# A change to a kernel

A Trainium2 kernel in raw Bass. Each change is traced through the code before it is run; then its result is given, and at the end why.

## The inputs

From the reference program:

~~~python
kernel_name = 'mk_prb_d2_jaxref_r8_26be14'
~~~

The reference program's inputs, by name, type and shape:

~~~text
L0_attn_x: float32 [32, 256, 128]
L0_attn_Wq: float32 [128, 128]
L0_attn_bq: float32 [128]
L0_attn_Wk: float32 [128, 128]
L0_attn_bk: float32 [128]
L0_attn_Wv: float32 [128, 128]
L0_attn_bv: float32 [128]
L0_attn_Wo: float32 [128, 128]
L0_attn_bo: float32 [128]
L0_ffn_gate_w: float32 [8, 128]
L0_ffn_wg: float32 [8, 128, 176]
L0_ffn_wu: float32 [8, 128, 176]
L0_ffn_wd: float32 [8, 176, 128]
L0_ffn_swg: float32 [128, 352]
L0_ffn_swu: float32 [128, 352]
L0_ffn_swd: float32 [352, 128]
L1_attn_Wq: float32 [128, 128]
L1_attn_bq: float32 [128]
L1_attn_Wk: float32 [128, 128]
L1_attn_bk: float32 [128]
L1_attn_Wv: float32 [128, 128]
L1_attn_bv: float32 [128]
L1_attn_Wu: float32 [128, 128]
L1_attn_bu: float32 [128]
L1_attn_Wo: float32 [128, 128]
L1_attn_bo: float32 [128]
L1_attn_scale: float32 [128]
L1_ffn_w_router: float32 [8, 128]
L1_ffn_w1: float32 [8, 128, 512]
L1_ffn_b1: float32 [8, 512]
L1_ffn_w2: float32 [8, 512, 128]
L1_ffn_b2: float32 [8, 128]
~~~

## The kernel

This version passes the check below. Parts that the changes do not touch are left out, as marked.

~~~python
import itertools
from contextlib import ExitStack
import concourse.bass as bass
import numpy as np
from concourse import mybir
from concourse.alu_op_type import AluOpType as ALU
F32 = mybir.dt.float32
I32 = mybir.dt.int32
BF16 = mybir.dt.bfloat16
F32R = mybir.dt.float32r
ACT = mybir.ActivationFunctionType
AX = mybir.AxisListType.X
P = 128
B, S, C = 32, 256, 128
TOK = B * S
NT = TOK // P
GT = 4
NG = NT // GT
ST = 16
NS = NT // ST
GPS = ST // GT
E = 8
K = 2
SLOTS = 256
HALF = SLOTS // P
SUB = 2 * HALF
NHALVES = (K * TOK - E) // SLOTS + E
NTILES = (NHALVES + 1) // 2
# ... lines 29 to 36 left out
H1, D1 = 8, 16
HEADS32 = 32 // D1
ROWTILES = P // 32
F0 = 176
F0P = 192
F0T = F0 - P
# ... lines 43 to 47 left out
NARROW = 32
# ... lines 49 to 56 left out
STATS = ({0: (0, 1, 2, 3), 1: (4, 5), 2: (6, 7), 3: (8, 9), 4: (10,), 5: (11,), 6: (12,), 7: (13, 14), 8: (15,)},
         {n - 5: (n,) for n in range(8, 16)})
COLUMNS = ({s + 1: g for s, g in STATS[0].items()},
           {1: (0, 1, 2, 3), 2: (4, 5), 3: (6, 7), **{n - 4: (n,) for n in range(8, 16)}})
LOGITS = ({s + (2 if s else 1): g for s, g in STATS[0].items()},
          {1: (0, 1, 2, 3), 3: (4, 5), 4: (6, 7), **{n - 3: (n,) for n in range(8, 16)}})
# ... lines 63 to 76 left out
LEAD = 2
STEPS0 = NG + LEAD + 2
STEPS1 = NG + LEAD + 3
NSTAGE, NIN, NOUT, NJOIN, NSIDE = 4, 4, 4, 3, 6
# ... lines 81 to 89 left out
LAST_ADD = {2 * g + 11: g for g in range(13)}
# ... lines 91 to 96 stand in the diff
    return sum(len(g) for s, g in LOGITS[layer].items() if s < step)
# ... lines 98 to 104 stand in the diff
    p = np.arange(P)
    blocks = {
        "ident": np.eye(P),
        "before": p[:, None] < p[None, :],
        "causal": 0.5 * (p[:, None] <= p[None, :]),
# ... lines 110 to 115 stand in the diff
        "number": p[:, None],
        "twice": 2 * (np.arange(NT)[None, :] * P + p[:, None]),
    }
    at, cols = {}, 0
# ... lines 120 to 122 left out
    return np.concatenate([b.astype(np.float32) for b in blocks.values()], axis=1), at
# ... lines 124 to 128 left out
        self.e, self.sem, self.n = engine, sem, 0
# ... lines 130 to 133 left out
def build(nc, t, out):
    const_np, at = constants()
    with ExitStack() as ctx:
        pe, dve, act, pool, sp = nc.tensor, nc.vector, nc.scalar, nc.gpsimd, nc.sync
        def sb(name, shape, dt=F32):
            return ctx.enter_context(nc.sbuf_tensor(name, shape, dt))
        def sem(name):
            return ctx.enter_context(nc.semaphore(name))
# ... lines 142 to 147 left out
        place_of_xT = sb("place_of_xT", [P, NT * P + 16])
# ... lines 149 to 162 stand in the diff
        rstd = sb("rstd", [P, NT])
# ... lines 164 to 168 left out
        logit = [sb(f"logit{i}", [P, ST, E]) for i in range(2)]
# ... lines 170 to 176 left out
        before = [sb(f"before{i}", [P, NG, 8 + E]) for i in range(2)]
# ... lines 178 to 183 left out
        starts_i = [sb(f"starts_i{n}", [P, E], I32) for n in range(2)]
# ... lines 185 to 191 stand in the diff
        ident = const("ident")
        wo1s = w_attn1[:, 4 * C:5 * C]
# ... lines 194 to 207 left out
        a0 = plan_of("a0")
# ... lines 209 to 213 left out
        v0 = [a0(f"v{i}", [P, 512]) for i in range(2)]
        kvT0 = [a0(f"kvT{i}", [P, 2 * P]) for i in range(2)]
        mix0 = [a0(f"mix{i}", [P, 2 * C]) for i in range(2)]
# ... lines 217 to 223 stand in the diff
        w0_hi = a0("w_hi", [P, SPLIT0], F32R)
        w0 = a0("w", [P, W_LAYER0])
        w0_lo = nc.alloc_sbuf_tensor_at("a0_w_lo", [P, SPLIT0], F32R, offset=a0.at[0] - 4 * W_LAYER0)
        a1 = plan_of("a1")
        rows1 = [a1(f"rows{i}", [P, ST, ROW]) for i in range(1, NS)]
        k1 = a1("k", [P, 512])
        a1("gap", [P, NSTAGE * 2 * W0COLS + NIN * SUB * ROW - (NS - 1) * ST * ROW - 512])
        q1 = [a1(f"q{i}", [P, 512]) for i in range(2)]
        e1 = [a1(f"e{i}", [P, 512]) for i in range(2)]
        sq1 = a1("sq", [P, 512])
        uo1 = [a1(f"uo{i}", [P, 512]) for i in range(2)]
        u1 = [a1(f"u{1 - i}", [P, 512]) for i in range(2)][::-1]
        kh1 = [[a1(f"kh{i}{s}", [P, 512]) for s in range(HEADS32)] for i in range(2)]
        th1 = [a1(f"th{i}", [P, 512]) for i in range(2)]
        ktok1 = a1("ktok", [P, 2 * P])
        kv1 = [a1(f"kv{i}", [P, 2 * P]) for i in range(2)]
        en1 = [[a1(f"en{half}{i}", [P, 1024]) for i in range(2)] for half in range(2)]
# ... lines 241 to 243 left out
        x_hi = [ex(f"x_hi{i}", [P, 512], F32R) for i in range(2)]
        x_lo = [ex(f"x_lo{i}", [P, 512], F32R) for i in range(2)]
        tile_out = [ex(f"tile_out{i}", [P, SUB, C]) for i in range(NOUT)]
        w_hi = [ex(f"w_hi{i}", [P, 2, 512], F32R) for i in range(2)]
        hid = [[ex(f"hid{i}{c}", [P, 512]) for c in range(NC1)] for i in range(2)]
        gate_s = [ex(f"gate_s{i}", [P, 512]) for i in range(2)]
        b2o = ex("b2o", [P, 2, C])
# ... lines 251 to 255 left out
        stage = (stage0, stage1)
        w_lo = [[nc.alloc_sbuf_tensor_at(f"ex_w_lo{layer}{i}", [P, 2, (W0COLS, W1COLS)[layer]], F32R, offset=a)
                 for i, a in enumerate(places)] for layer, places in enumerate(stage_at)]
        pair = [ctx.enter_context(nc.psum_tensor(f"pair{i}", [P, 1024], F32)) for i in range(4)]
        bank = [pair[i // 2][:, 512 * (i % 2):512 * (i % 2 + 1)] for i in range(8)]
        x_dma = [sem(f"x_dma{g}") for g in range(NG)]
        const_dma, small_dma, out_dma = sem("const_dma"), sem("small_dma"), sem("out_dma")
        weight0_dma, weight1_dma = sem("weight0_dma"), sem("weight1_dma")
        w0_hi_here, w0_lo_here, xT_hi_here, xT_lo_here = sem("w0_hi_here"), sem("w0_lo_here"), sem("xT_hi_here"), sem("xT_lo_here")
        consts1_made = sem("consts1_made")
        dummy_dma, padding_dma, tails_dma = sem("dummy_dma"), sem("padding_dma"), sem("tails_dma")
        dve_own, act_own, pool_own = sem("dve_own"), sem("act_own"), sem("pool_own")
# ... lines 268 to 273 stand in the diff
        table_made, table_done = sem("table_made"), sem("table_done")
        send_dma = [sem(f"send_dma{i}") for i in range(NS)]
        q0_done, kv0_done, q0_exp, k0_exp, v0_ready = sem("q0_done"), sem("kv0_done"), sem("q0_exp"), sem("k0_exp"), sem("v0_ready")
        q0_ready, k0_ready, state0_done, kvT0_ready = sem("q0_ready"), sem("k0_ready"), sem("state0_done"), sem("kvT0_ready")
        mix0_done, mix0_ready, y0_done, x_att = sem("mix0_done"), sem("mix0_ready"), sem("y0_done"), sem("x_att")
        sg_done, su_done, sh_tanh, sh_s_ready, sh_ready = sem("sg_done"), sem("su_done"), sem("sh_tanh"), sem("sh_s_ready"), sem("sh_ready")
        in_dma = [sem(f"in_dma{i}") for i in range(NIN)]
        stage_dma = [sem(f"stage_dma{i}") for i in range(NSTAGE)]
        ret_dma = [sem(f"ret_dma{i}") for i in range(NOUT)]
        w_hi_here, w_lo_here, x_hi_here, x_lo_here = sem("w_hi_here"), sem("w_lo_here"), sem("x_hi_here"), sem("x_lo_here")
        xt_done, up_done, act_done, hid_ready = sem("xt_done"), sem("up_done"), sem("act_done"), sem("hid_ready")
        down_done, side_ready, out_ready = sem("down_done"), sem("side_ready"), sem("out_ready")
        joined_dma = [sem(f"joined_dma{i}") for i in range(NJOIN)]
# ... lines 287 to 293 stand in the diff
        y1_done, x_new, inv_ready = sem("y1_done"), sem("x_new"), sem("inv_ready")
# ... lines 295 to 301 left out
        def xTg(g):
            return xT[:, GT * g:GT * g + GT, :]
        def flat(ap):
            return ap.rearrange("p a b -> p (a b)")
# ... lines 306 to 312 stand in the diff
            for j in range(i - NOUT + 1, i + 1):
# ... lines 314 to 364 left out
        def tensor_program():
# ... lines 366 to 371 left out
            def logits(layer, groups, b, first=0):
                pe.wait_ge(xT_ready, layer * NG + groups[-1] + 1)
# ... lines 374 to 379 stand in the diff
                pe.matmul(bank[b][:, ST * E:2 * ST * E], ones_bf[:], flat(choice_bf[:]), start=True, stop=True).then_inc(ranks_done, 1)
            def tile_table(layer, b):
                pe.wait_ge(table_made, layer + 1)
                pe.matmul(bank[b][:, 0:160], ones[:], flat(spread[:]), start=True, stop=True).then_inc(table_done, 1)
            def bias_by_token(b, a, n):
                pe.matmul(blocks(bank[b], n), ones_r[:, 0:P], bias[:, a:a + n].unsqueeze(1).to_broadcast([P, 512 // n, n]),
                          start=True, stop=False, skip_group_check=True)
            def bias_by_feature(b, a):
                pe.matmul(bank[b], bias[:, a:a + C], ones_r[:], start=True, stop=False)
# ... lines 389 to 393 left out
            def queries0(g):
# ... lines 395 to 401 stand in the diff
                if g + LEAD > TABLE[0]:
# ... lines 403 to 460 left out
            def columns0(step, k):
                groups = COLUMNS[0].get(step, ())
# ... lines 463 to 470 stand in the diff
            pe.wait_ge(const_dma, 16)
            for n in range(GPS):
# ... lines 473 to 480 left out
            for step in range(LEAD, STEPS0):
                g, e = step - LEAD, step - LEAD - 1
# ... lines 483 to 497 stand in the diff
                    tile_table(0, 0)
                if new:
                    shared_gate(g, 1)
                    keys_values0(g, 1)
# ... lines 502 to 507 stand in the diff
                    shared_up(g, 2)
# ... lines 509 to 514 left out
            def rows_to_columns(layer, n, b):
                i = layer * NTILES + n
# ... lines 517 to 527 stand in the diff
                    pe.matmul(o[:, of_half], wh, x_lo[i % 2][:, of_half], start=False, stop=False)
                    m = pe.matmul(o[:, of_half], wl, x_hi[i % 2][:, of_half], start=False, stop=True)
                return m
            def banks_of_up0(n):
                if n == 0:
                    pe.wait_ge(q0_ready, NG)
# ... lines 534 to 546 left out
            def down0(n):
                if n >= 1:
                    pe.wait_ge(out_ready, n)
# ... lines 550 to 556 stand in the diff
                m.then_inc(down_done, 1)
            def up1(n, c):
                i = NTILES + n
                if c == 0:
                    pe.wait_ge(w_lo_here, i + 1)
                    pe.wait_ge(x_lo_here, i + 1)
                if n >= 1:
                    pe.wait_ge(act_done, 2 * NTILES + NC1 * (n - 1) + c + 1)
                product(bank[c], i, c * P).then_inc(up_done, 1)
            def down1(n):
                i = NTILES + n
                b = 5 + n % 2
# ... lines 569 to 575 stand in the diff
                m.then_inc(down_done, 1)
            def next_layer(n):
                if n in EX_COLUMNS or n in (EX_LOGITS, EX_RANKS):
                    pe.wait_ge(x_lo_here, min(n + 2, NTILES))
# ... lines 580 to 601 left out
            def q_of(g):
# ... lines 603 to 629 stand in the diff
            def state1(g):
# ... lines 631 to 641 stand in the diff
                if i == 0:
# ... lines 643 to 665 left out
            def gather(e, s):
# ... lines 667 to 669 left out
                for tile in range(GT):
# ... lines 671 to 684 stand in the diff
                    m = pe.matmul(bank[2][:, i * C:(i + 1) * C], uo1[y % 2][:, i * P:(i + 1) * P], wo1s, start=True, stop=True)
                m.then_inc(y1_done, 1)
            pe.wait_ge(out_ready, NTILES)
            pe.wait_ge(consts1_made, 1)
            for step in range(LEAD, STEPS1):
                g, e, y = step - LEAD, step - LEAD - 1, step - LEAD - 2
                new, old, last = 0 <= g < NG, 0 <= e < NG, 0 <= y < NG
                if new:
                    q_of(g)
# ... lines 694 to 704 stand in the diff
                if step in RANKS[1]:
                    ranks(1, RANKS[1][step], ranks_bank(1, step))
                if step == TABLE[1]:
# ... lines 708 to 713 stand in the diff
                    u_of(g)
                    if last:
# ... lines 716 to 735 stand in the diff
                        pe.wait_ge(kv1_ready, g + 1)
                    pe.wait_ge(tot_here, y + 1)
# ... lines 738 to 750 left out
        def vector_program():
# ... lines 752 to 879 left out
            def biases(a, b):
                own(dve.tensor_copy(bias[:, a:b], bias_raw[:, a:b]))
                own(dve.tensor_tensor(bias_raw[:, a:b], bias_raw[:, a:b], bias[:, a:b].bitcast(F32), ALU.subtract))
                own(dve.tensor_scalar(bias_raw[:, a:b], bias_raw[:, a:b], const("row")[:, 1:2], None, ALU.mult))
                return dve.scalar_tensor_tensor(bias[:, a:b], bias[:, a:b].bitcast(F32), const("row")[:, 0:1], bias_raw[:, a:b], ALU.mult, ALU.add)
            def constants_once():
                dve.wait_ge(const_dma, 16)
                dve.wait_ge(small_dma, NSMALL * 16)
                dve.tensor_copy(before_bf[:], const("before"))
# ... lines 889 to 894 stand in the diff
                dve.wait_ge(w0_hi_here, 1)
                dve.tensor_scalar(w0[:, SD0:], w0[:, SD0:], 0.5, None, ALU.mult)
                dve.tensor_tensor(w0_lo[:], w0[:, 0:SPLIT0], w0_hi[:].bitcast(F32), ALU.subtract).then_inc(w0_lo_here, 1)
# ... lines 898 to 904 stand in the diff
            def queries0(g):
# ... lines 906 to 908 left out
                dve.scalar_tensor_tensor(q0[g % 2][:], bank[0], bq0p1[:], q0e[:], ALU.add, ALU.max).then_inc(q0_ready, 1)
            def keys0(g, h):
                src = blocks(bank[1 + h], 2 * C)
# ... lines 912 to 973 left out
            def split_weights(layer, n):
# ... lines 975 to 985 stand in the diff
                other, gate1, gate2, gate = (gate_t[i % NSIDE][:, k, :, :] for k in range(4))
                mine = tile_first[layer][:, 2 * n:2 * n + 2].unsqueeze(2).to_broadcast([P, 2, HALF])
# ... lines 988 to 994 left out
                dve.tensor_tensor(gate, gate1, gate2, ALU.add)
                dve.scalar_tensor_tensor(address[i % NSIDE][:], other, 0.0, r[:, :, :, TOK2], ALU.not_equal, ALU.add).then_inc(side_ready, 1)
# ... lines 997 to 1008 stand in the diff
                by_half = o[:].rearrange("p (h s) c -> p h s c", h=2)
                b2 = stage[1][i % NSTAGE][:, :, F1 + NC1 * C + NC1:F1 + NC1 * C + NC1 + C]
                gate = gate_t[i % NSIDE][:, 3, :, :].rearrange("p h s -> p (h s)")
# ... lines 1012 to 1020 stand in the diff
# ... lines 1021 to 1028 left out
            for n in range(NTILES + 1):
# ... lines 1030 to 1040 left out
                for g in EX_SHIFT.get(n, ()):
# ... lines 1042 to 1057 stand in the diff
                dve.wait_ge(u1_tanh, g + 1)
                if g == 1:
                    results_back(dve, NTILES - 1)
                dve.scalar_tensor_tensor(u1[g % 2][:], th1[1][:], 1.0, bank[1], ALU.add, ALU.mult).then_inc(u1_ready, 1)
# ... lines 1062 to 1065 left out
            def mask_energies(e, s):
# ... lines 1067 to 1070 left out
                dve.tensor_tensor(blocks(en1[0][i % 2][:]), blocks(pair[2][:]),
                                  const("causal").unsqueeze(1).to_broadcast([P, 8, P]), ALU.mult).then_inc(en_dve, 1)
            def gated(e):
                dve.wait_ge(av_done, 2 * (e + 1))
# ... lines 1075 to 1083 stand in the diff
                own(dve.tensor_scalar(r[:, 2, :], r[:, 1, :], float(C) ** -0.5, RMS_EPS, ALU.mult, ALU.add))
# ... lines 1085 to 1092 left out
            for step in range(LEAD, STEPS1):
                g, e, y, x = (step - LEAD - i for i in range(4))
                new, old, last = 0 <= g < NG, 0 <= e < NG, 0 <= y < NG
# ... lines 1096 to 1108 stand in the diff
                    values1(g)
# ... lines 1110 to 1142 left out
        def scalar_program():
# ... lines 1144 to 1157 left out
            def columns(layer, g, b):
                act.wait_ge(tr_done, layer * NG + g + 1)
                act.activation(flat(xTg(g)), bank[b], ACT.Copy).then_inc(xT_ready, 1)
            def keep_logits(layer, step):
                groups, b = LOGITS[layer][step], logits_bank(layer, step)
                s, a, n = groups[0] // GPS, GT * (groups[0] % GPS), GT * len(groups)
# ... lines 1164 to 1170 stand in the diff
            def queries0(g):
                act.wait_ge(q0_done, g + 1)
                if g >= 1:
                    act.wait_ge(q0_ready, g)
                own(act.activation(q0e[:], bank[0], ACT.Relu, bias=bq0neg[:], scale=-1.0))
                act.activation(q0e[:], q0e[:], ACT.Exp, scale=-1.0).then_inc(q0_exp, 1)
            def keys0(g, h):
                src = blocks(bank[1 + h], 2 * C)
# ... lines 1179 to 1213 left out
            for step in range(LEAD, STEPS0):
                g, e = step - LEAD, step - LEAD - 1
                new, old = 0 <= g < NG, 0 <= e < NG
# ... lines 1217 to 1222 stand in the diff
                    keep_logits(0, step)
                if len(groups) > 0:
# ... lines 1225 to 1243 left out
            def split_weights(layer, n):
                i = layer * NTILES + n
                u = (2 * F0P, F1)[layer]
# ... lines 1247 to 1271 stand in the diff
            def weigh0(i):
                if i >= NOUT:
# ... lines 1274 to 1280 stand in the diff
            split_weights(0, 0)
# ... lines 1282 to 1304 left out
            def minus_exp(done, g, b, e, ready, said):
# ... lines 1306 to 1319 stand in the diff
                if g >= 1:
                    act.wait_ge(ready, g)
                act.activation(th[:], bank[b], ACT.Tanh, scale=0.5).then_inc(said, 1)
            def keys_by_token(g):
# ... lines 1324 to 1330 stand in the diff
                if i >= 2:
                    act.wait_ge(av_done, i - 1)
                act.activation(en1[1][i % 2][:], pair[3][:], ACT.Copy, scale=0.5).then_inc(en_copied, 1)
            def squares(e):
                act.wait_ge(uo_ready, e + 1)
# ... lines 1336 to 1362 stand in the diff
                    columns(1, n, 1 - k)
                s, names = ROUTE[1].get(step, NO_ROUTE)
# ... lines 1365 to 1468 left out
def kernel(**inputs):
# ... lines 1470 to 1480 left out
    b1 = i["L1_ffn_b1"].reshape(E, NC1, P).transpose(0, 2, 1)
# ... lines 1482 to 1494 stand in the diff
        "w_attn1": np.concatenate([i[f"L1_attn_W{n}"].T for n in "qkvuo"], axis=1),
        "bo1": np.broadcast_to(i["L1_attn_bo"][None, :], (P, C)),
# ... lines 1497 to 1509 left out
~~~

## The check

Each version is built for the chip and then run in the instruction-level simulator with its race detector on. The run must end, and the outputs must be finite and agree with the reference within bounds. A version can fail by a data race, a semaphore race, a deadlock, NaN or inf, wrong values, a read of memory that it has not written, or a refusal by the build. The simulator fills memory that was never written with NaN and refuses most reads of bytes that still belong to an earlier tile.

## Change 1, to the kernel above

~~~diff
--- before.py
+++ after.py
@@ -91,6 +91,8 @@
 LAST_STORE = {2 * g + 13: g for g in range(12)}
 def last_tile(g):
     return min(2 * g + 5, NTILES - 1)
+def halves(n):
+    return 1 if n % NTILES == NTILES - 1 and NHALVES % 2 else 2
 def columns_before(layer, step):
     return sum(len(g) for s, g in COLUMNS[layer].items() if s < step)
 def logits_before(layer, step):
@@ -98,7 +100,11 @@
 def ranks_before(layer, step):
     return sum(s < step for s in RANKS[layer])
 def logits_bank(layer, step):
-    return (4, 6)[layer] if step == 1 else 0
+    return (4, 6)[layer] if step == 1 else (6, 2)[layer]
+def has_sums(layer, step):
+    return step > 1 and (step in LOGITS[layer] or layer == 1 and LEAD + 2 <= step < NG + LEAD + 2)
+def sums_upto(layer, step):
+    return sum(has_sums(m, n) for m in range(layer + 1) for n in range(STEPS1) if m < layer or n <= step)
 def ranks_bank(layer, step):
     return 0 if layer == 0 else 6 if step == 1 else 3
 def constants():
@@ -110,6 +116,7 @@
         "heads0": p[:, None] // D0 == p[None, :] // D0,
         "heads1": 0.5 * (p[:, None] // D1 == p[None, :] // D1),
         "head_of_32": (p[:, None] // D1) % HEADS32 == np.arange(HEADS32)[None, :],
+        "minus_head": -1 * ((p[:, None] // D1) % HEADS32 == np.arange(HEADS32)[None, :]),
         "row": p[:, None] == np.arange(2)[None, :],
         "first": np.broadcast_to(E - np.arange(E), (P, E)),
         "regions": np.broadcast_to(np.arange(E) * REGION, (P, E)),
@@ -149,14 +156,16 @@
         consts = sb("consts", [P, const_np.shape[1]])
         w_attn1 = sb("w_attn1", [P, 5 * C])
         gates = sb("gates", [P, 2, C])
-        cols = sb("cols", [P, 2])
+        cols = sb("cols", [P, 4])
         bo1 = sb("bo1", [P, C])
         ones_bf = sb("ones_bf", [P, P], BF16)
         ones = sb("ones", [P, P])
         before_bf = sb("before_bf", [P, P], BF16)
         bq0p1 = sb("bq0p1", [P, 1])
         bq0neg = sb("bq0neg", [P, 1])
-        bias = sb("bias", [P, 7 * C], F32R)
+        bqk1p1 = sb("bqk1p1", [P, 2])
+        bqk1neg = sb("bqk1neg", [P, 2])
+        bias = sb("bias", [P, 5 * C], F32R)
         ones_r = sb("ones_r", [P, 512], F32R)
         stats_t = sb("stats_t", [P, NT, 6])
         moments = sb("moments", [P, NT, 2])
@@ -185,7 +194,8 @@
         rms = sb("rms", [P, 2, 4, GT])
         gate_t = [sb(f"gate_t{i}", [P, 4, 2, HALF]) for i in range(NSIDE)]
         address = [sb(f"address{i}", [P, 2, HALF], I32) for i in range(NSIDE)]
-        v_heads = [sb(f"v_heads{i}", [P, HEADS32, GT, C]) for i in range(2)]
+        sums_t = sb("sums_t", [P, 3 * P])
+        v_heads = [sb(f"v_heads{i}", [P, GT, ROWTILES, HEADS32 + 1, D1]) for i in range(2)]
         def const(name):
             a, n = at[name]
             return consts[:, a:a + n]
@@ -217,7 +227,7 @@
         sh_s = [a0(f"sh_s{i}", [P, 512]) for i in range(3)]
         sh_h = [[a0(f"sh_h{i}{c}", [P, 512]) for c in range(3)] for i in range(2)]
         pads = a0("pads", [P, E, HALF, ROW])
-        bias_raw = a0("bias_raw", [P, 7 * C])
+        bias_raw = a0("bias_raw", [P, 5 * C])
         pad_addresses = a0("pad_addresses", [P, NPAD, HALF])
         xT_hi = [a0(f"xT_hi{i}", [P, 512], F32R) for i in range(2)]
         xT_lo = [a0(f"xT_lo{i}", [P, 512], F32R) for i in range(2)]
@@ -268,6 +278,7 @@
         consts_made, pads_made = sem("consts_made"), sem("pads_made")
         var_ready, rstd_ready, shift_ready, rows_ready = sem("var_ready"), sem("rstd_ready"), sem("shift_ready"), sem("rows_ready")
         tr_done, xT_ready = sem("tr_done"), sem("xT_ready")
+        sums_done, sums_here = sem("sums_done"), sem("sums_here")
         logits_done, logits_here, chosen, shifted = sem("logits_done"), sem("logits_here"), sem("chosen"), sem("shifted")
         exps_here, ranks_done, ranks_read = sem("exps_here"), sem("ranks_done"), sem("ranks_read")
         placed, planned = sem("placed"), sem("planned")
@@ -287,7 +298,7 @@
         x_joined = sem("x_joined")
         q1_done, k1_done, v1_done, u1_done = sem("q1_done"), sem("k1_done"), sem("v1_done"), sem("u1_done")
         q1_exp, k1_exp, v1_tanh, u1_tanh = sem("q1_exp"), sem("k1_exp"), sem("v1_tanh"), sem("u1_tanh")
-        q1_ready, k1_ready, v1_ready, u1_ready, kh1_ready = sem("q1_ready"), sem("k1_ready"), sem("v1_ready"), sem("u1_ready"), sem("kh1_ready")
+        q1_max, k1_max, q1_ready, v1_ready, u1_ready, kh1_ready = sem("q1_max"), sem("k1_max"), sem("q1_ready"), sem("v1_ready"), sem("u1_ready"), sem("kh1_ready")
         kt_done, ktok_ready, state1_done, kv1_ready = sem("kt_done"), sem("ktok_ready"), sem("state1_done"), sem("kv1_ready")
         en_done, en_copied, en_pool, en_dve, av_done = sem("en_done"), sem("en_copied"), sem("en_pool"), sem("en_dve"), sem("av_done")
         uo_ready, sq_ready, ss_done, tot_here, root_here = sem("uo_ready"), sem("sq_ready"), sem("ss_done"), sem("tot_here"), sem("root_here")
@@ -306,7 +317,7 @@
         def blocks(ap, b=P):
             return ap.rearrange("p (a b) -> p a b", b=b)
         def returns(i):
-            return HALF if i % NTILES == NTILES - 1 and NHALVES % 2 else SUB
+            return HALF * halves(i)
         def returned(i):
             return 16 * sum(returns(j) for j in range(i % NOUT, i + 1, NOUT))
         def results_back(engine, i):
@@ -374,6 +385,20 @@
                 for i, (g, j) in enumerate(itertools.product(groups, range(GT)), GT * first):
                     m = pe.matmul(bank[b][:, E * i:E * i + NARROW], xTg(g)[:, j, :], gates[:, layer, 0:NARROW], start=True, stop=True)
                 m.then_inc(logits_done, len(groups))
+            def by_columns(b, c, w, x):
+                for j in range(GT):
+                    m = pe.matmul(bank[b][NARROW * j:NARROW * (j + 1), c:c + P], w, x[:, j * P:(j + 1) * P], start=True, stop=True)
+                return m
+            def logits_by_columns(layer, step, c):
+                groups = LOGITS[layer][step]
+                pe.wait_ge(xT_ready, layer * NG + groups[-1] + 1)
+                for k, g in enumerate(groups):
+                    m = by_columns(logits_bank(layer, step), c + k * P, gates[:, layer, 0:NARROW], flat(xTg(g)))
+                return m
+            def sums_to_rows(b, c, n):
+                for k in range(n):
+                    m = pe.transpose(bank[b][:, c + k * P:c + (k + 1) * P], sums_t[:, c + k * P:c + (k + 1) * P], ident)
+                return m
             def ranks(layer, s, b):
                 pe.wait_ge(chosen, layer * NS + s + 1)
                 pe.matmul(bank[b][:, 0:ST * E], before_bf[:], flat(choice_bf[:]), start=True, stop=True)
@@ -395,7 +420,6 @@
                 pe.wait_ge(xT_lo_here, g + 1)
                 pe.wait_ge(xT_ready, columns_before(0, g + LEAD))
                 if g >= 1:
-                    pe.wait_ge(logits_here, logits_before(0, g + LEAD))
                     pe.wait_ge(q0_ready, g)
                 if ranks_before(0, g + LEAD):
                     pe.wait_ge(ranks_read, ranks_before(0, g + LEAD))
@@ -463,8 +487,6 @@
                 if k < len(groups):
                     pe.wait_ge(q0_ready, step - LEAD + 1)
                     pe.wait_ge(xT_ready, groups[k])
-                    if logits_before(0, step + 1) > GPS:
-                        pe.wait_ge(logits_here, logits_before(0, step + 1))
                     if ranks_before(0, step + 1):
                         pe.wait_ge(ranks_read, ranks_before(0, step + 1))
                     transposes(0, groups[k], 0)
@@ -483,15 +505,19 @@
                 new, old = 0 <= g < NG, 0 <= e < NG
                 if new:
                     queries0(g)
+                if has_sums(0, step):
+                    if e >= 1:
+                        pe.wait_ge(mix0_ready, e)
+                    logits_by_columns(0, step, 0).then_inc(sums_done, 1)
+                if new:
                     shared_gate(g, 0)
                     shared_up(g, 0)
                     keys_values0(g, 0)
-                if step in LOGITS[0]:
-                    pe.wait_ge(q0_ready, g + 1)
-                    logits(0, LOGITS[0][step], logits_bank(0, step))
+                if has_sums(0, step):
+                    pe.wait_ge(sums_here, sums_upto(0, step))
+                    sums_to_rows(6, 0, len(LOGITS[0][step])).then_inc(logits_done, len(LOGITS[0][step]))
                 if step in RANKS[0]:
                     pe.wait_ge(q0_ready, g + 1)
-                    pe.wait_ge(logits_here, logits_before(0, step + 1))
                     ranks(0, RANKS[0][step], ranks_bank(0, step))
                 if step == TABLE[0]:
                     pe.wait_ge(q0_ready, g + 1)
@@ -502,6 +528,8 @@
                     columns0(step, 0)
                     shared_up(g, 1)
                 if old:
+                    if has_sums(0, step):
+                        pe.wait_ge(logits_here, logits_before(0, step + 1))
                     state0(e)
                 if new:
                     shared_gate(g, 2)
@@ -517,11 +545,11 @@
                 if n >= 1:
                     pe.wait_ge(x_lo_here, i)
                 pe.wait_ge(in_dma[i % NIN], 32 * (i // NIN + 1))
-                for s in range(SUB):
+                for s in range(HALF * halves(n)):
                     m = pe.transpose(bank[b][:, s * P:(s + 1) * P], tile_in[i % NIN][:, s, 0:C], ident)
                 m.then_inc(xt_done, 1)
             def product(o, i, c0):
-                for h in range(2):
+                for h in range(halves(i)):
                     wh, wl = w_hi[i % 2][:, h, c0:c0 + P], w_lo[i // NTILES][i % NSTAGE][:, h, c0:c0 + P]
                     of_half = slice(SLOTS * h, SLOTS * (h + 1))
                     pe.matmul(o[:, of_half], wh, x_hi[i % 2][:, of_half], start=True, stop=False)
@@ -550,7 +578,7 @@
                 else:
                     pe.wait_ge(x_att, NG)
                 pe.wait_ge(hid_ready, 2 * n + 2)
-                for i in range(SUB):
+                for i in range(HALF * halves(n)):
                     for c in range(2):
                         m = pe.matmul(bank[7][:, i * C:(i + 1) * C], hid[n % 2][c][:, i * P:(i + 1) * P],
                                       stage[0][n % NSTAGE][:, i // HALF, 2 * F0P + c * C:2 * F0P + (c + 1) * C], start=(c == 0), stop=(c == 1))
@@ -569,7 +597,7 @@
                 if n >= 2:
                     pe.wait_ge(out_ready, i - 1)
                 pe.wait_ge(act_done, 2 * NTILES + NC1 * n + NC1)
-                for s in range(SUB):
+                for s in range(HALF * halves(n)):
                     for c in range(NC1):
                         m = pe.matmul(bank[b][:, s * C:(s + 1) * C], hid[n % 2][c][:, s * P:(s + 1) * P],
                                       stage[1][i % NSTAGE][:, s // HALF, F1 + c * C:F1 + (c + 1) * C], start=(c == 0), stop=(c == NC1 - 1))
@@ -603,27 +631,25 @@
                 if g >= 1:
                     pe.wait_ge(v1_ready, g)
                 pe.wait_ge(xT_ready, NG + columns_before(1, g + LEAD))
-                pe.wait_ge(logits_here, NG + logits_before(1, g + LEAD))
-                bias_by_feature(0, 3 * C)
-                pe.matmul(bank[0], w_attn1[:, 0:C], flat(xTg(g)), start=False, stop=True).then_inc(q1_done, 1)
+                pe.wait_ge(logits_here, NG + GPS)
+                pe.matmul(bank[0], w_attn1[:, 0:C], flat(xTg(g)), start=True, stop=True).then_inc(q1_done, 1)
             def k_of(g):
                 pe.wait_ge(xT_ready, NG + columns_before(1, g + LEAD))
                 if g >= 1:
                     pe.wait_ge(u1_ready, g)
-                bias_by_feature(1, 4 * C)
-                pe.matmul(bank[1], w_attn1[:, C:2 * C], flat(xTg(g)), start=False, stop=True).then_inc(k1_done, 1)
+                pe.matmul(bank[1], w_attn1[:, C:2 * C], flat(xTg(g)), start=True, stop=True).then_inc(k1_done, 1)
             def v_of(g):
-                pe.wait_ge(q1_ready, g + 1)
-                bias_by_token(0, 5 * C, C)
+                pe.wait_ge(q1_max, g + 1)
+                bias_by_token(0, 3 * C, C)
                 for i in range(GT):
                     m = pe.matmul(bank[0][:, C * i:C * (i + 1)], xTg(g)[:, i, :], w_attn1[:, 2 * C:3 * C], start=False, stop=True, skip_group_check=True)
                 m.then_inc(v1_done, 1)
             def u_of(g):
-                pe.wait_ge(k1_ready, g + 1)
-                bias_by_feature(1, 6 * C)
+                pe.wait_ge(k1_max, g + 1)
+                bias_by_feature(1, 4 * C)
                 pe.matmul(bank[1], w_attn1[:, 3 * C:4 * C], flat(xTg(g)), start=False, stop=True).then_inc(u1_done, 1)
             def keys_by_token(g):
-                pe.wait_ge(k1_ready, g + 1)
+                pe.wait_ge(k1_max, g + 1)
                 for h in range(2):
                     m = pe.transpose(bank[2][:, h * P:(h + 1) * P], k1[:, 2 * h * P:(2 * h + 1) * P], ident)
                 m.then_inc(kt_done, 1)
@@ -631,11 +657,8 @@
                 pe.wait_ge(ktok_ready, g + 1)
                 pe.wait_ge(v1_ready, g + 1)
                 for h in range(2):
-                    for s in range(HEADS32):
-                        def head_columns(a):
-                            return a.rearrange("p (n s d) -> p n s d", s=HEADS32, d=D1)[:, :, s, :]
-                        m = pe.matmul(head_columns(bank[2][:, h * P:(h + 1) * P]), ktok1[:, h * P:(h + 1) * P],
-                                      head_columns(v_heads[g % 2][:, s, 2 * h, :]), start=True, stop=True)
+                    m = pe.matmul(bank[2][:, h * P:(h + 1) * P].rearrange("p (n s d) -> p n s d", s=HEADS32, d=D1),
+                                  ktok1[:, h * P:(h + 1) * P], v_heads[g % 2][:, 2 * h, :, 0:HEADS32 + 1:2, :], start=True, stop=True)
                 m.then_inc(state1_done, 1)
             def energies(e, s):
                 i = 2 * e + s
@@ -671,14 +694,9 @@
                     for j in range(ROWTILES):
                         c = ((j % 2) * GT + tile) * P
                         m = pe.matmul(bank[3][32 * j:32 * j + 32, tile * P:(tile + 1) * P],
-                                      v_heads[e % 2][:, s, tile, 32 * j:32 * j + 32], en1[j // 2][i % 2][:, c:c + P],
+                                      v_heads[e % 2][:, tile, j, s:s + 2, :].rearrange("p s d -> p (s d)"), en1[j // 2][i % 2][:, c:c + P],
                                       start=False, stop=(s == HEADS32 - 1 and tile == GT - 1), skip_group_check=True)
                 m.then_inc(av_done, 1)
-            def squares(y):
-                pe.wait_ge(sq_ready, y + 1)
-                for i in range(GT):
-                    m = pe.matmul(bank[2][:, i * P:i * P + NARROW], sq1[:, i * P:(i + 1) * P], ones[:, 0:NARROW], start=True, stop=True)
-                m.then_inc(ss_done, 1)
             def output1(y):
                 pe.wait_ge(uo_ready, y + 1)
                 for i in range(GT):
@@ -694,11 +712,16 @@
                     k_of(g)
                 if old:
                     energies(e, 0)
-                if last:
+                if has_sums(1, step):
                     pe.wait_ge(kv1_ready, min(g, NG))
                     if y >= 1:
                         pe.wait_ge(x_new, y)
-                    squares(y)
+                    if step in LOGITS[1]:
+                        m = logits_by_columns(1, step, P)
+                    if last:
+                        pe.wait_ge(sq_ready, y + 1)
+                        m = by_columns(2, 0, ones[:, 0:NARROW], sq1[:])
+                    m.then_inc(sums_done, 1)
                 if step in RANKS[1] or step == TABLE[1]:
                     pe.wait_ge(sq_ready, y + 1)
                     pe.wait_ge(uo_ready, y + 1)
@@ -708,6 +731,12 @@
                     tile_table(1, 3)
                 if new:
                     v_of(g)
+                if has_sums(1, step):
+                    pe.wait_ge(sums_here, sums_upto(1, step))
+                    if last:
+                        sums_to_rows(2, 0, 1).then_inc(ss_done, 1)
+                    if step in LOGITS[1]:
+                        sums_to_rows(2, P, len(LOGITS[1][step])).then_inc(logits_done, len(LOGITS[1][step]))
                 if old:
                     energies(e, 1)
                 if new:
@@ -716,20 +745,18 @@
                         pe.wait_ge(tot_here, y + 1)
                     elif g >= 1:
                         pe.wait_ge(kv1_ready, g)
+                    if step in LOGITS[1]:
+                        pe.wait_ge(logits_here, NG + logits_before(1, step + 1))
                     keys_by_token(g)
                 if old:
                     from_state(e)
                     gather(e, 0)
-                if step in LOGITS[1]:
-                    pe.wait_ge(v1_ready, g + 1)
-                    logits(1, LOGITS[1][step], logits_bank(1, step))
                 if new:
                     state1(g)
                 for k, n in enumerate(COLUMNS[1].get(step, ())):
                     pe.wait_ge(u1_ready, g + 1)
                     if k == 1:
                         pe.wait_ge(v1_ready, g + 1)
-                        pe.wait_ge(logits_here, NG + logits_before(1, step + 1))
                     transposes(1, n, 1 - k)
                 if last:
                     if new:
@@ -889,6 +916,8 @@
                 dve.tensor_copy(ends[:, 0, :], const("regions"))
                 dve.tensor_scalar(bq0p1[:], cols[:, 0:1], 1.0, None, ALU.add)
                 dve.tensor_scalar(bq0neg[:], cols[:, 0:1], -1.0, None, ALU.mult)
+                dve.tensor_scalar(bqk1p1[:], cols[:, 2:4], 1.0, None, ALU.add)
+                dve.tensor_scalar(bqk1neg[:], cols[:, 2:4], -1.0, None, ALU.mult)
                 dve.tensor_scalar(ones_r[:], consts[:, 0:512], 0.0, 1.0, ALU.mult, ALU.add)
                 biases(0, 3 * C).then_inc(consts_made, 1)
             def weights_once():
@@ -898,7 +927,7 @@
             def next_layer_once():
                 dve.wait_ge(weight1_dma, 32)
                 own(dve.tensor_scalar(wo1s, wo1s, cols[:, 1:2], 0.5, ALU.mult, ALU.mult))
-                biases(3 * C, 7 * C).then_inc(consts1_made, 1)
+                biases(3 * C, 5 * C).then_inc(consts1_made, 1)
             def split_columns(g):
                 dve.wait_ge(xT_hi_here, g + 1)
                 dve.tensor_tensor(xT_lo[g % 2][:], flat(xTg(g)), xT_hi[g % 2][:].bitcast(F32), ALU.subtract).then_inc(xT_lo_here, 1)
@@ -975,11 +1004,13 @@
                 i = layer * NTILES + n
                 u = (2 * F0P, F1)[layer]
                 dve.wait_ge(w_hi_here, i + 1)
-                dve.tensor_tensor(w_lo[layer][i % NSTAGE][:, :, 0:u], stage[layer][i % NSTAGE][:, :, 0:u], w_hi[i % 2][:, :, 0:u].bitcast(F32), ALU.subtract).then_inc(w_lo_here, 1)
+                k = halves(n)
+                dve.tensor_tensor(w_lo[layer][i % NSTAGE][:, 0:k, 0:u], stage[layer][i % NSTAGE][:, 0:k, 0:u], w_hi[i % 2][:, 0:k, 0:u].bitcast(F32), ALU.subtract).then_inc(w_lo_here, 1)
             def split_rows(layer, n, b):
                 i = layer * NTILES + n
                 dve.wait_ge(x_hi_here, i + 1)
-                dve.tensor_tensor(x_lo[i % 2][:], bank[b], x_hi[i % 2][:].bitcast(F32), ALU.subtract).then_inc(x_lo_here, 1)
+                a = slice(0, SLOTS * halves(n))
+                dve.tensor_tensor(x_lo[i % 2][:, a], bank[b][:, a], x_hi[i % 2][:, a].bitcast(F32), ALU.subtract).then_inc(x_lo_here, 1)
             def side(layer, n):
                 i = layer * NTILES + n
                 r = tile_in[i % NIN][:].rearrange("p (h s) c -> p h s c", h=2)
@@ -997,12 +1028,13 @@
             def hidden0(n, c):
                 b = 3 * (n % 2)
                 k = (P, F0T)[c]
-                up = bank[b + 1][0:P, :] if c == 0 else bank[b + 2][64:64 + F0T, :]
+                a = slice(0, SLOTS * halves(n))
+                up = bank[b + 1][0:P, a] if c == 0 else bank[b + 2][64:64 + F0T, a]
                 dve.wait_ge(act_done, 2 * n + c + 1)
                 dve.wait_ge(up_done, 3 * n + 2 + c)
                 if n >= 2:
                     dve.wait_ge(down_done, n - 1)
-                dve.tensor_tensor(hid[n % 2][c][0:k, :], gate_s[c][0:k, :], up, ALU.mult).then_inc(hid_ready, 1)
+                dve.tensor_tensor(hid[n % 2][c][0:k, a], gate_s[c][0:k, a], up, ALU.mult).then_inc(hid_ready, 1)
             def weigh1(n):
                 i = NTILES + n
                 o = tile_out[i % NOUT]
@@ -1012,9 +1044,10 @@
                 dve.wait_ge(ret_dma[i % NOUT], returned(i - NOUT))
                 dve.wait_ge(down_done, i + 1)
                 own(dve.tensor_tensor(b2o[:], b2, bo1[:].unsqueeze(1).to_broadcast([P, 2, C]), ALU.add))
-                own(dve.tensor_tensor(by_half, blocks(bank[5 + n % 2], C).rearrange("p (h s) c -> p h s c", h=2),
-                                      b2o[:].unsqueeze(2).to_broadcast([P, 2, HALF, C]), ALU.add))
-                dve.tensor_tensor(o[:], o[:], gate.unsqueeze(2).to_broadcast([P, SUB, C]), ALU.mult).then_inc(out_ready, 1)
+                k = halves(n)
+                own(dve.tensor_tensor(by_half[:, 0:k], blocks(bank[5 + n % 2], C).rearrange("p (h s) c -> p h s c", h=2)[:, 0:k],
+                                      b2o[:, 0:k].unsqueeze(2).to_broadcast([P, k, HALF, C]), ALU.add))
+                dve.tensor_tensor(o[:, 0:HALF * k], o[:, 0:HALF * k], gate[:, 0:HALF * k].unsqueeze(2).to_broadcast([P, HALF * k, C]), ALU.mult).then_inc(out_ready, 1)
             def collect(layer, g):
                 n = layer * NG + g
                 j = joined[n % NJOIN]
@@ -1042,16 +1075,16 @@
                     shifts(1, g)
                 for name in EX_ROUTE.get(n, ""):
                     routing[name](1, 0)
-            def elu(exp, g, b, e, dst, ready):
+            def elu_plus_one(exp, g, b, e, dst, ready):
                 dve.wait_ge(exp, g + 1)
-                dve.scalar_tensor_tensor(dst[:], e[:], -1.0, bank[b], ALU.add, ALU.max).then_inc(ready, 1)
+                dve.scalar_tensor_tensor(dst[:], bank[b], bqk1p1[:, b:b + 1], e[:], ALU.add, ALU.max).then_inc(ready, 1)
             def values1(g):
                 dve.wait_ge(v1_tanh, g + 1)
                 if g >= 2:
                     dve.wait_ge(av_done, 2 * (g - 1))
                 for s in range(HEADS32):
-                    dst, t_s, z_s = (a.rearrange("p (n s d) -> p n s d", s=HEADS32, d=D1)[:, :, s, :]
-                                     for a in (v_heads[g % 2][:, s, :, :].rearrange("p i c -> p (i c)"), th1[0][:], bank[0]))
+                    t_s, z_s = (a.rearrange("p (n s d) -> p n s d", s=HEADS32, d=D1)[:, :, s, :] for a in (th1[0][:], bank[0]))
+                    dst = v_heads[g % 2][:].rearrange("p i n s d -> p (i n) s d")[:, :, 2 * s, :]
                     m = dve.scalar_tensor_tensor(dst, t_s, 1.0, z_s, ALU.add, ALU.mult)
                 m.then_inc(v1_ready, 1)
             def units1(g):
@@ -1075,9 +1108,6 @@
                 if e >= 2:
                     dve.wait_ge(y1_done, e - 1)
                 dve.tensor_tensor(uo1[e % 2][:], bank[3], u1[e % 2][:], ALU.mult).then_inc(uo_ready, 1)
-            def totals(y):
-                dve.wait_ge(ss_done, y + 1)
-                dve.tensor_copy(rms[:, y % 2, 0, :], blocks(bank[2])[:, :, 0]).then_inc(tot_here, 1)
             def inverse_rms(y):
                 r = rms[:, y % 2, :, :]
                 dve.wait_ge(root_here, y + 1)
@@ -1096,13 +1126,11 @@
                 if 0 <= x < NG:
                     add_attention1(x)
                 if new:
-                    elu(q1_exp, g, 0, e1[0], q1[g % 2], q1_ready)
+                    elu_plus_one(q1_exp, g, 0, e1[0], q1[g % 2], q1_max)
                 if old:
                     mask_energies(e, 0)
                 if new:
-                    elu(k1_exp, g, 1, e1[1], k1, k1_ready)
-                if last:
-                    totals(y)
+                    elu_plus_one(k1_exp, g, 1, e1[1], k1, k1_max)
                 for n in STATS[1].get(step - 1, ()):
                     shifts(1, n)
                 if new:
@@ -1164,7 +1192,15 @@
                 act.wait_ge(logits_done, layer * NG + groups[-1] + 1)
                 if layer * NS + s >= 2:
                     act.wait_ge(chosen, layer * NS + s - 1)
-                act.activation(logit[s % 2][:, a:a + n, :], blocks(bank[b][:, 0:E * n], E), ACT.Copy).then_inc(logits_here, len(groups))
+                if step == 1:
+                    src = blocks(bank[b][:, 0:E * n], E)
+                else:
+                    c = P * layer
+                    src = blocks(bank[b][:, c:c + NARROW * n], NARROW)[:, :, 0:E]
+                act.activation(logit[s % 2][:, a:a + n, :], src, ACT.Copy).then_inc(logits_here, len(groups))
+            def keep_sums(layer, step, a, b):
+                act.wait_ge(sums_done, sums_upto(layer, step))
+                act.activation(sums_t[:, a:b], bank[logits_bank(layer, step)][:, a:b], ACT.Copy).then_inc(sums_here, 1)
             def exponentials(layer, s):
                 act.wait_ge(shifted, layer * NS + s + 1)
                 act.activation(score[:], score[:], ACT.Exp).then_inc(exps_here, 1)
@@ -1217,6 +1253,9 @@
                 groups = COLUMNS[0].get(step, ())
                 if new:
                     queries0(g)
+                if has_sums(0, step):
+                    keep_sums(0, step, 0, P * len(LOGITS[0][step]))
+                if new:
                     shared_tanh(g, 0)
                     keys0(g, 0)
                 if step in LOGITS[0]:
@@ -1247,25 +1286,28 @@
                 act.wait_ge(stage_dma[i % NSTAGE], 32 * (i // NSTAGE + 1))
                 if n >= 2:
                     act.wait_ge(up_done, 3 * (n - 1) if layer == 0 else 3 * NTILES + NC1 * (n - 1))
-                act.activation(w_hi[i % 2][:, :, 0:u], stage[layer][i % NSTAGE][:, :, 0:u], ACT.Copy).then_inc(w_hi_here, 1)
+                k = halves(n)
+                act.activation(w_hi[i % 2][:, 0:k, 0:u], stage[layer][i % NSTAGE][:, 0:k, 0:u], ACT.Copy).then_inc(w_hi_here, 1)
             def split_rows(layer, n, b):
                 i = layer * NTILES + n
                 act.wait_ge(xt_done, i + 1)
-                act.activation(x_hi[i % 2][:], bank[b], ACT.Copy).then_inc(x_hi_here, 1)
+                a = slice(0, SLOTS * halves(n))
+                act.activation(x_hi[i % 2][:, a], bank[b][:, a], ACT.Copy).then_inc(x_hi_here, 1)
             def silu(n, c):
                 b = 3 * (n % 2)
                 k = (P, F0T)[c]
                 act.wait_ge(up_done, 3 * n + 1 + 2 * c)
                 if n >= 1:
                     act.wait_ge(hid_ready, 2 * (n - 1) + c + 1)
-                act.activation(gate_s[c][0:k, :], bank[b + 2 * c][0:k, :], ACT.Silu).then_inc(act_done, 1)
+                a = slice(0, SLOTS * halves(n))
+                act.activation(gate_s[c][0:k, a], bank[b + 2 * c][0:k, a], ACT.Silu).then_inc(act_done, 1)
             def gelu(n, c):
                 i = NTILES + n
                 b1 = F1 + NC1 * C + c
                 act.wait_ge(up_done, 3 * NTILES + NC1 * n + c + 1)
                 if c == 0 and n >= 2:
                     act.wait_ge(down_done, i - 1)
-                for h in range(2):
+                for h in range(halves(n)):
                     of_half = slice(SLOTS * h, SLOTS * (h + 1))
                     m = act.activation(hid[n % 2][c][:, of_half], bank[c][:, of_half], ACT.Gelu, bias=stage[1][i % NSTAGE][:, h, b1:b1 + 1])
                 m.then_inc(act_done, 1)
@@ -1274,7 +1316,7 @@
                     act.wait_ge(ret_dma[i % NOUT], returned(i - NOUT))
                 act.wait_ge(side_ready, i + 1)
                 act.wait_ge(down_done, i + 1)
-                for s in range(SUB):
+                for s in range(HALF * halves(i)):
                     m = act.activation(tile_out[i % NOUT][:, s, :], bank[7][:, s * C:(s + 1) * C], ACT.Copy,
                                        scale=gate_t[i % NSIDE][:, 3, s // HALF, s % HALF:s % HALF + 1])
                 m.then_inc(out_ready, 1)
@@ -1306,14 +1348,17 @@
                 act.wait_ge(done, g + 1)
                 if g >= 1:
                     act.wait_ge(ready, g)
-                own(act.activation(e[:], bank[b], ACT.Relu, scale=-1.0))
+                own(act.activation(e[:], bank[b], ACT.Relu, bias=bqk1neg[:, b:b + 1], scale=-1.0))
                 act.activation(e[:], e[:], ACT.Exp, scale=-1.0).then_inc(said, 1)
+            def queries1(g):
+                act.wait_ge(q1_max, g + 1)
+                act.activation(q1[g % 2][:], q1[g % 2][:], ACT.Copy, bias=-1.0).then_inc(q1_ready, 1)
             def heads1(g):
-                act.wait_ge(k1_ready, g + 1)
+                act.wait_ge(k1_max, g + 1)
                 if g >= 2:
                     act.wait_ge(en_done, 2 * (g - 1))
                 for s in range(HEADS32):
-                    m = act.activation(kh1[g % 2][s][:], k1[:], ACT.Copy, scale=const("head_of_32")[:, s:s + 1])
+                    m = act.activation(kh1[g % 2][s][:], k1[:], ACT.Identity, bias=const("minus_head")[:, s:s + 1], scale=const("head_of_32")[:, s:s + 1])
                 m.then_inc(kh1_ready, 1)
             def tanh1(done, g, b, th, ready, said):
                 act.wait_ge(done, g + 1)
@@ -1324,7 +1369,7 @@
                 act.wait_ge(kt_done, g + 1)
                 if g >= 1:
                     act.wait_ge(state1_done, g)
-                act.activation(ktok1[:], bank[2][:, 0:2 * P], ACT.Copy).then_inc(ktok_ready, 1)
+                act.activation(ktok1[:], bank[2][:, 0:2 * P], ACT.Copy, bias=-1.0).then_inc(ktok_ready, 1)
             def copy_energies(e, s):
                 i = 2 * e + s
                 act.wait_ge(en_done, i + 1)
@@ -1336,27 +1381,36 @@
                 if e >= 1:
                     act.wait_ge(ss_done, e)
                 act.activation(sq1[:], bank[3], ACT.Square).then_inc(sq_ready, 1)
+            def totals(y):
+                act.wait_ge(ss_done, y + 1)
+                act.wait_ge(logits_done, NG + logits_before(1, y + LEAD + 3))
+                act.activation(rms[:, y % 2, 0, :], blocks(bank[2][:, 0:P], NARROW)[:, :, 0], ACT.Copy).then_inc(tot_here, 1)
             for step in range(LEAD, STEPS1):
                 g, e, y = step - LEAD, step - LEAD - 1, step - LEAD - 2
                 new, old, last = 0 <= g < NG, 0 <= e < NG, 0 <= y < NG
                 if new:
-                    minus_exp(q1_done, g, 0, e1[0], q1_ready, q1_exp)
+                    minus_exp(q1_done, g, 0, e1[0], q1_max, q1_exp)
                 if last:
                     squares(y)
                 if old:
                     copy_energies(e, 0)
-                if new:
-                    minus_exp(k1_done, g, 1, e1[1], k1_ready, k1_exp)
+                if has_sums(1, step):
+                    keep_sums(1, step, 0 if last else P, P * (1 + len(LOGITS[1].get(step, ()))))
+                if new:
+                    minus_exp(k1_done, g, 1, e1[1], k1_max, k1_exp)
                     tanh1(v1_done, g, 0, th1[0], v1_ready, v1_tanh)
+                if last:
+                    totals(y)
+                if step in LOGITS[1]:
+                    keep_logits(1, step)
                 if old:
                     copy_energies(e, 1)
                 if new:
+                    queries1(g)
                     tanh1(u1_done, g, 1, th1[1], u1_ready, u1_tanh)
                     keys_by_token(g)
                 for n in COLUMNS[1].get(step, ()):
                     normalise(1, n)
-                if step in LOGITS[1]:
-                    keep_logits(1, step)
                 if new:
                     heads1(g)
                 for k, n in enumerate(COLUMNS[1].get(step, ())):
@@ -1482,13 +1536,13 @@
     b2 = np.broadcast_to(i["L1_ffn_b2"][:, None, :], (E, P, C))
     experts1 = np.concatenate([i["L1_ffn_w1"], w2, b1, b2], axis=2)
     swd = padded_rows(i["L0_ffn_swd"], 3 * P)
-    bias = np.concatenate([i[f"L0_attn_b{n}"] for n in "kvo"] + [i[f"L1_attn_b{n}"] for n in "qkvu"])[None, :]
+    bias = np.concatenate([i[f"L0_attn_b{n}"] for n in "kvo"] + [i[f"L1_attn_b{n}"] for n in "vu"])[None, :]
     arrays = {
         "x": i["L0_attn_x"].reshape(TOK, C),
         "consts": constants()[0],
         "pad_addresses": np.broadcast_to(padding_addresses(), (P, NPAD, HALF)),
         "gates": np.stack([padded(i["L0_ffn_gate_w"].T, C), padded(i["L1_ffn_w_router"].T, C)], axis=1),
-        "cols": np.stack([i["L0_attn_bq"], i["L1_attn_scale"]], axis=1),
+        "cols": np.stack([i["L0_attn_bq"], i["L1_attn_scale"], i["L1_attn_bq"], i["L1_attn_bk"]], axis=1),
         "bias": padded_rows(np.concatenate([bias, bias], axis=0), P),
         "w0": np.concatenate([*(i[f"L0_attn_W{n}"].T for n in "qkv"), padded(i["L0_ffn_swg"], FSP), padded(i["L0_ffn_swu"], FSP),
                               i["L0_attn_Wo"].T, swd[0:P], swd[P:2 * P], swd[2 * P:3 * P]], axis=1),
~~~

### Trace

1. Hunks in order.
- `halves(n)`: 1 for the last expert tile. `logits_bank` after step 1: bank 6 (layer 0), bank 2 (layer 1). New `has_sums`, `sums_upto`.
- `minus_head` constant; `cols` 4 wide; `bqk1p1`, `bqk1neg`; `bias` 5C; `sums_t` [P,384]; `v_heads` [P,4,4,3,16].
- Semaphores `sums_done`, `sums_here`, `q1_max`, `k1_max`.
- PE: `by_columns`, `logits_by_columns`, `sums_to_rows`; `logits_here` waits dropped in `queries0`, `columns0`, ranks, the `COLUMNS[1]` loop; added before `state0` and `keys_by_token`.
- Expert loops cut to `halves`.
- `q_of`/`k_of` lose the bias matmul; `state1` merges into one matmul for each `h`; `squares` replaced by `by_columns`.
- DVE `elu_plus_one`, new `values1` destination, `totals` moved to ACT; ACT `keep_sums`, `queries1`, biases of -1.
- Host `bias`, `cols`.

2. Constants: NG=16, NHALVES=(16384-8)//256+8=71, NTILES=36, so `halves(35)=1`. LOGITS[0] steps 1,3..10; LOGITS[1] steps 1,3,4,5..12. `has_sums(0,·)` holds for 3..10, 8 in all. `has_sums(1,·)` holds for 3..19. `sums_upto(1,3)`=9, `sums_upto(1,19)`=25. PE increments `sums_done` once per such step and ACT `sums_here` once: the counts agree.

3. Layout. `by_columns` puts token block j of group k on partitions 32j..32j+31, columns c+kP.., rows = gate column. Outputs start at 0/32/64/96; the Trainium skill, "TensorE: Matmul & The Clock Gate", says the output's start partition is the column tile, at those four positions. All 128 partitions are written. After the transpose, column kP+32j+e holds expert e of tile j, so `blocks(bank[b][:, c:c + NARROW * n], NARROW)[:, :, 0:E]` gives n=4·len(groups) tiles in order. Widest case: layer 1, two groups, columns 128..383, inside `sums_t`. At step 3 `last` is false and `keep_sums` copies 128..383, the written range. For the squares, `ones[:, 0:NARROW]` sums over feature partitions; column 32j of the transpose is tile j's total, which `[:, :, 0]` takes.

4. Layer 0, bank 6. Does `logits_by_columns` overwrite something unread? The previous readers are `keep_logits(step-1)` and, judging by `wait_ge(mix0_ready, e)` and the new wait before `state0(e)`, the state path. Step s: `mix0_ready >= e` orders it behind mix of group e-1, made after `state0(e-1)` in step s-1, which waited on `logits_here`. At step 3 (e=0) there is no earlier sum. Whether bank 6 has further users is in the left-out lines 403 to 460. `sums_to_rows` waits `sums_here`; `keep_logits` waits `logits_done`; `state0` waits `logits_here`. The dropped `logits_here` waits guarded bank 0, which no longer holds logits. `sums_t` is rewritten by ACT after its own `keep_logits(step-1)` wait on `logits_done`, which follows the PE's reads.

5. Layer 0 deadlock? ACT order: `queries0`, `keep_sums`, `shared_tanh`, `keys0`, `keep_logits`. PE: queries, sums, gate/up/keys, `sums_to_rows`. `keep_sums` needs only `sums_done`, issued before any PE wait on `shared_tanh`. `xT_ready` for LOGITS step 3 (groups 4,5) comes from COLUMNS step 2, an earlier step. No cycle among printed lines.

6. Layer 1, bank 2 per step: sums write, `keep_sums`, transposes, `totals`/`keep_logits`, `keys_by_token`, ACT copy, `state1`, kv1 read, `output1`, add. The sums write waits `kv1_ready >= min(g,16)` and `x_new >= y`, the two last readers. Step 4: `ss_done` goes to 1 after the first transpose, and the second transpose into columns 128..383 may still be running while `totals` reads columns 0..127 of the same bank. The Trainium skill, "PSUM — Partial Sum Buffer", says other addresses of one bank and quadrant still collide. The line `act.wait_ge(logits_done, NG + logits_before(1, y + LEAD + 3))` closes it: y=0 gives steps <5, 16+4+2+2=24, exactly the count after that transpose. `keys_by_token` waits `tot_here >= y+1` and `logits_here`: step 3, 16+4+2=22. `output1` waits `tot_here`. Steps 18, 19: only the square sums, `kv1_ready >= 16`.

7. `sq1`: ACT `squares(e)` waits `ss_done >= e`, which now follows the PE read of `sq1` by two stages. ACT order `minus_exp`, `squares(y)`, `copy_energies`, `keep_sums` matches the PE order q, k, energies, sums, v. `squares` needs `uo_ready`; the DVE position of `gated` is left out, and the PE waited on `sq_ready` at this same point before. `sums_t` rewrite: in steps with `last`, `totals(y-1)` waited `ss_done` and `logits_done`; at step 4, `keep_logits(1,3)` did.

8. `rms[:, y%2, 0, :]` is now written by ACT. The root stage reading it is left out. If that is an ACT instruction it formerly needed `wait_ge(tot_here)` across engines, and that wait is untouched by the diff. Rewriting at y+2: `inverse_rms` prints writes to index 2 from index 1 only; the index-0 reader of y incremented `root_here`, and ACT passes waits on later PE and DVE work between.

9. q path. DVE writes `q1[g%2]` = max(z+b+1, exp(-relu(-z-b))) = elu+1, then increments `q1_max`. ACT `queries1` waits `q1_max`, subtracts 1 in place, increments `q1_ready`. The `q1_ready` waits of `energies` are left out and keep the name; they run one step later. `v_of` needs only bank 0 freed: `q1_max`. `e1[0]` reuse waits `q1_max >= g`. DVE rewrite of `q1[g%2]` at g+2 follows `q1_exp`, hence `q1_done`, issued on PE behind the reads of step g+1.

10. k path. `k1` holds elu+1; `heads1` gives k·m - m; `ktok1` takes bias -1. `k1` rewrite at g+1 follows `k1_exp`, which ACT issues after `heads1(g)` with an `own` wait between. `bqk1p1`/`bqk1neg` are written in `constants_once` after `small_dma`, before `consts_made`. Host bias order k,v,o,v,u matches offsets 3C and 4C. `Copy` with an immediate bias: the Trainium skill, "ScalarE: Activation LUTs", has scale and bias as immediates before the lookup; the pointer bias goes through `Identity`.

11. `v_heads`. `values1` writes slots 0 and 2; `gather` reads `s:s + 2`, i.e. [v0, slot 1] or [slot 1, v1]. Slot 1 must be zero. No hunk writes it. The old layout [P,2,4,128] also needed zeros in the other head's columns, so a zeroing instruction stands in left-out lines, unchanged by the diff. A whole-tile `v_heads[i][:]` memset fits both shapes; that line is not printed, so no fault is shown. `state1` reads `0:3:2`, slots 0 and 2, in order n,s,d, 128 columns: matches the output view.

12. Last expert tile. Transposes, splits, products, activations, down matmuls and weighing all cover 256 slots only; each stage reads what the previous wrote. Increments per call are unchanged, so `up_done`, `act_done`, `out_ready` counts hold. `returns` was already HALF there. `q_of` now waits `logits_here >= 20`, the step-1 group, always met.

13. Space: `bias` -1024 B, `bias_raw` -1024 B, `v_heads` 2×(4096→3072 B), `sums_t` +1536 B: a net fall. The shorter `bias_raw` shifts later a0 tensors; overlaps with other plans cannot be formed from the printed lines.

14. No printed line gives a fault. The riskiest new access is `totals` reading bank 2 beside the logits transposes, closed by its `logits_done` wait. Residual risks, in order: an unprinted user of bank 6 or a shifted a0 alias (race), the immediate bias on `Copy` (refusal), slot 1 of `v_heads`. The forecast is a pass.

Verdict before the run: it passes the check (chance of passing: 66 in 100).

### Result

The version passed the check. It also gave the right result on a Trainium2 chip.

## Why change 1 passed

A near version failed with a data race:

~~~text
PsumBankConflict: PSUM bank conflict (core 0): Activation READ(pair1) and the earlier PE WRITE(pair1) both use PSUM bank 2, partitions 0-31, and nothing orders them: the earlier instruction is PE instruction #2332 and engine Activation is only synchronized with PE instructions through #2330.
Prior Instruction I-7746 :  PE Matmult out=[dt.float32@pair1_set+256:[[1024, 128], [1, 128]]] in=[dt.float32@consts_set:[[727, 128], [1, 128]], dt.float32@sums_t_set+256:[[384, 128], [1, 128]]] start_tensor_calc=True stop_tensor_calc=True is_transpose=True tile_size=(128, 128) tile_position=(0, 0)  update:S[logits_done]+=2
[cut]
~~~

From that version to this one:

~~~diff
--- before.py
+++ after.py
@@ -1384,4 +1384,5 @@
             def totals(y):
                 act.wait_ge(ss_done, y + 1)
+                act.wait_ge(logits_done, NG + logits_before(1, y + LEAD + 3))
                 act.activation(rms[:, y % 2, 0, :], blocks(bank[2][:, 0:P], NARROW)[:, :, 0], ACT.Copy).then_inc(tot_here, 1)
             for step in range(LEAD, STEPS1):
~~~

The weakest place is PSUM bank 2 in layer 1, which now holds both the square sums and the logits. PE issues `sums_to_rows(2, 0, 1).then_inc(ss_done, 1)` and directly after it the logits transposes, from column 128 of the same bank. `totals` on ScalarE reads only `bank[2][:, 0:P]`, and `ss_done` covers only the first transpose.

The rule is the one that step 6 cites: two engines on one bank and quadrant collide even at different addresses. The line that keeps it right is `act.wait_ge(logits_done, NG + logits_before(1, y + LEAD + 3))`. For y=0 it waits for 16+4+2+2=24, the count after the last transpose of step 4.

The near version lacks that line. Its message names a transpose to `pair1_set+256` with `logits_done` +=2, so a step with two groups: 3 or 4. `totals` first runs in step 4. ScalarE is synchronized through #2330, likely the `ss_done` transpose, and the write is #2332, two later. The reading instruction is cut from the message, but the diff fixes it as `totals`: that is the only ScalarE read between the missing wait and `keep_logits`, which waits for the same count, 24, itself. The near version on a chip: not run.

Before the change the logits went to bank 0 after step 1, so `ss_done` alone guarded this read.

The trace in hindsight. Step 6 decided it: it named the bank 2 collision, the closing wait and the count 24. One phrase there is false: "the second transpose into columns 128..383". Step 4 has two logits transposes, into columns 128..255 and 256..383, and the message names the latter.

Steps 4 (other users of bank 6), 7 (position of `gated`), 8 (reader of `rms`), 9 (`q1_ready` waits), 11 (zeroing of `v_heads` slot 1) and 13 (a0 overlaps) rested on left-out lines. The result settles them: no race was reported, the build accepted `Copy` with `bias=-1.0`, and the values were right in the simulator and on the chip run.

To carry over. When a change packs two matmul or transpose results into different columns of one PSUM bank, check that each ScalarE or VectorE reader waits on a count covering the last PE write to that bank that can still be in flight, not only the write of the columns it reads.
